# A change to a kernel

A Trainium2 kernel in raw Bass for eight cores. Each change is traced through the code before it is run; then its result is given, and at the end why.

## The inputs

From the reference program:

~~~python
kernel_name = 'mk_adj_resnorm_d1_adj_r2_5cf552'
_drawn_inputs = setup_inputs
def setup_inputs(seed: int=0):
    np.random.seed(seed)
    _w = jnp.asarray
    def _rec_inputs():
        import jax
        import jax.numpy as jnp
        _gk = jax.random.key(seed)
        x = 7.22e-05 + 1 * jax.random.normal(jax.random.fold_in(_gk, 1), (8, 1024, 512), jnp.float32)
        _a = jax.random.bernoulli(jax.random.fold_in(_gk, 2), 0.00390625, (1024, 1024))
        _a = jnp.logical_or(_a, jnp.eye(1024, dtype=bool))
        _af = _a.astype(jnp.float32)
        adj = _af
        return (x, adj)
    x, adj = _rec_inputs()
    def _L0_gnn_setup():
        import jax, jax.numpy as jnp
        import numpy as np
        EPS = 1e-08
        def _row_stochastic_causal(A, causal_mask):
            A = A * causal_mask
            deg = jnp.maximum(A.sum(axis=-1, keepdims=True), EPS)
            return A / deg
        key = jax.random.key(seed)
        k = jax.random.split(key, 5)
        B, N, D = (4, 1024, 512)
        s = 1.0 / np.sqrt(D)
        h = jax.random.normal(k[0], (B, N, D), dtype=jnp.float32)
        W_lang = jax.random.normal(k[1], (D, D), dtype=jnp.float32) * s
        W_grav = jax.random.normal(k[2], (D, D), dtype=jnp.float32) * s
        W_V = jax.random.normal(k[3], (D, D), dtype=jnp.float32) * s
        W_O = jax.random.normal(k[4], (D, D), dtype=jnp.float32) * s
        causal_mask = jnp.tril(jnp.ones((N, N), dtype=jnp.float32))
        gate_logit = jnp.zeros((), jnp.float32)
        log_sigma = jnp.zeros((), jnp.float32)
        return {'h': h, 'causal_mask': causal_mask, 'W_lang': W_lang, 'W_grav': W_grav, 'W_V': W_V, 'W_O': W_O, 'gate_logit': gate_logit, 'log_sigma': log_sigma}
    _L0_gnn_all = _L0_gnn_setup()
    _L0_gnn_in = {k: v for k, v in _L0_gnn_all.items() if k in ('W_lang', 'W_grav', 'W_V', 'W_O', 'gate_logit', 'log_sigma')}
    del _L0_gnn_all
    return {'x': x, 'adj': adj, 'L0_gnn_W_lang': _L0_gnn_in['W_lang'], 'L0_gnn_W_grav': _L0_gnn_in['W_grav'], 'L0_gnn_W_V': _L0_gnn_in['W_V'], 'L0_gnn_W_O': _L0_gnn_in['W_O'], 'L0_gnn_gate_logit': _L0_gnn_in['gate_logit'], 'L0_gnn_log_sigma': _L0_gnn_in['log_sigma']}
def setup_inputs(seed=0):
    import zlib
    import numpy as np
    out = dict(_drawn_inputs(seed))
    spreads = {}
    factors = {}
    for name, (base, spread) in spreads.items():
        noise = np.random.default_rng([zlib.crc32(name.encode()), seed]).standard_normal(out[name].shape)
        drawn = base * np.exp(spread * noise) if base else spread * noise
        out[name] = jnp.asarray(drawn.astype(out[name].dtype))
    for name, factor in factors.items():
        out[name] = (out[name] * factor).astype(out[name].dtype)
    return out
~~~

## The kernel

This version passes the check below. Parts that the changes do not touch are left out, as marked.

~~~python
from contextlib import ExitStack
import concourse.bass as bass
from concourse import mybir
P = 128
F32 = mybir.dt.float32
F16 = mybir.dt.float16
U32 = mybir.dt.uint32
ALU = mybir.AluOpType
ACT = mybir.ActivationFunctionType
AX_X = mybir.AxisListType.X
CORES = 8
EPS = 1e-8
LN_EPS = 1e-5
K_SCALE = 2.0 ** 13
TOP = 4.0
EXPONENT = 0x7F800000
BANK = 512
BANKS = 8
DMA = 16
HI, LO = 0, 1
L, G = 0, 1
WL, WG, WV, WO, WVO = range(5)
def program(nc, x, xT, adj, WlT, Wg_blocks, Wv, WoT, gate_logit, log_sigma, y):
    N, D = x.shape
    NT = N // P
    DC = D // P
    HALVES = N // BANK
    UPPER = NT * (NT - 1) // 2
    DIAG = 2 * UPPER
    row_base = [sum(NT - 1 - r for r in range(i)) for i in range(NT)]
    HALF = NT // 2
    halves = [slice(h * BANK, (h + 1) * BANK) for h in range(HALVES)]
    x_pieces = [(0, c, c + 1) for c in range(DC)] + [(1, c, c + 2) for c in range(0, DC, 2)]
    w_pieces = [(WL, c, c + 1) for c in range(DC)]
    w_pieces += [(n, c, c + 2) for n in (WG, WV, WO) for c in range(0, DC, 2)]
    w_pieces.append((WVO, 0, DC))
    pieces_of = [[p for p, piece in enumerate(w_pieces) if piece[0] == n] for n in range(5)]
    setup_jobs = [("raw", (L, c, 0)) for c in range(DC)] + [("z", (L, c, 1)) for c in range(DC)]
    setup_jobs += [("z", (G, c, h)) for h in (1, 0) for c in range(DC)] + [("wvo", i) for i in range(DC)]
    SETUP = len(setup_jobs)
    RAW = DC
    G_FROM = 2 * DC
    ZS = 4 * DC
    def zs_to(n):
        return min(n + 1, ZS)
    SETUP_BANKS = 7
    TOP_BANK = 7
    top_after = {11: "vo"}
    w_top_after = {8: (WV,), 9: (WO,)}
    scale_after = {11: ("vo", WV, WO + 1)}
    hi_after = {3: pieces_of[WG], 11: pieces_of[WV], 12: pieces_of[WO]}
    tops = {name: n + 1 for n, name in enumerate(("l", "x", "g", "vo", "wvo"))}
    scales = tops
    LAST = NT - 1
    GRAM_BANKS = (2, 0)
    V_FIRST = 3
    v_before = [(3,), (5,)] + [()] * (NT - 2)
    v_around = [(4,), (6,), (7,)] + [()] * (NT - 3)
    KT_SLOTS = 4
    out_in_row = [()] * 3 + [(0,), (1,), (2,), (3,), (4,)]
    residual_in_row = [()] * 4 + [(0,), (1,), (2,), (3,)]
    normalise_in_row = [()] * 5 + [(0,), (1,), (2,)]
    out_banks = [4, 5] * (NT // 2)
    def rest(in_row):
        return range(in_row[LAST][-1] + 1, NT)
    with ExitStack() as ctx:
        def sb(name, shape, dt=F32):
            return ctx.enter_context(nc.sbuf_tensor(name, shape, dt))
        def signal(name):
            return ctx.enter_context(nc.semaphore(name))
        banks = ctx.enter_context(nc.psum_tensor("banks", [P, BANKS, BANK], F32))
        gram = [banks[:, b:b + 2, :].rearrange("p b n -> p (b n)") for b in GRAM_BANKS]
        proj = [banks[:, 4, :], banks[:, 5, :]]
        row_ps = [banks[:, 6, :], banks[:, 7, :]]
        deg_ps = banks[:, 6, 0:2]
        dinv_ps = banks[:, 6, 2:4]
        spread_ps = banks[:, 7, 0:2 * P]
        mask = sb("mask", [P, NT * NT, P])
        wl = sb("wl", [P, 2, DC, D], F16)
        wg = sb("wg", [P, 2, DC, D], F16)
        wvo = sb("wvo", [P, 2, DC, D], F16)
        ident = sb("ident", [P, P])
        xT32 = sb("xT32", [P, HALVES, DC, BANK])
        xs = sb("xs", [P, 2, DC, N], F16)
        z = [sb("zl", [P, 2, DC, N], F16), sb("zg", [P, 2, DC, N], F16)]
        vo = sb("vo", [P, 2, NT, D], F16)
        low_l = sb("low_l", [P, HALF * NT + HALF * HALF, P])
        low_g_late = sb("low_g_late", [P, HALF * HALF, P])
        acc = [sb("acc_l", [P, LAST, P]), sb("acc_g", [P, LAST, P])]
        rn_b = sb("rn_b", [P, N])
        nsq_b = sb("nsq_b", [P, N])
        rmask = sb("rmask", [P, N - P])
        a_row = sb("a_row", [P, 2, N - P])
        e_row = sb("e_row", [P, 2, N - P])
        coef_b = sb("coef_b", [P, 2, P])
        k_row = sb("k_row", [P, 2, N - P], F16)
        wpart = sb("wpart", [P, 3, DC])
        wmax = sb("wmax", [P, 5])
        wtop = sb("wtop", [P, 5])
        wscale = sb("wscale", [P, 5])
        wtmp = sb("wtmp", [P, 6])
        xpart = sb("xpart", [P, len(x_pieces)])
        xmax = sb("xmax", [P, 1])
        xtop = sb("xtop", [P, 1])
        sx = sb("sx", [P, 1])
# ... lines 106 to 130 left out
        x_loaded = [signal(f"x_piece{n}_loaded") for n in range(len(x_pieces))]
        wl_loaded = [signal(f"wl{c}_loaded") for c in range(DC)]
        w_loaded = {n: [signal(f"w{n}_half{h}_loaded") for h in range(2)] for n in (WG, WV, WO)}
        scalars_loaded = signal("scalars_loaded")
        mask_loaded = signal("mask_loaded")
        rows_loaded = signal("rows_loaded")
        turned = [[signal(f"row{i}_{part}_turned") for i in range(LAST)] for part in ("hi", "lo")]
        y_stored = signal("y_stored")
        proj_ready = signal("proj_ready")
        top_spread = signal("top_spread")
        gram_ready = [signal("gram_l_ready"), signal("gram_g_ready")]
# ... lines 142 to 144 left out
        out_ready = signal("out_ready")
        x_hi = [signal(f"x_half{h}_hi") for h in range(HALVES)]
        fraw_ready = signal("fraw_ready")
        w_hi = signal("w_hi")
        scalars_exp = signal("scalars_exp")
        proj_hi = signal("proj_hi")
# ... lines 151 to 159 left out
        top_found = signal("top_found")
        scale_ready = signal("scale_ready")
        w_lo = signal("w_lo")
        proj_drained = signal("proj_drained")
# ... lines 164 to 178 left out
        vec_link = signal("vec_link")
# ... lines 180 to 182 left out
        wl_scaled = signal("wl_scaled")
        wl_lo = signal("wl_lo")
        x_scaled = signal("x_scaled")
        x_lo = [signal(f"x_half{h}_lo") for h in range(HALVES)]
        mask_ready = signal("mask_ready")
        norm_ready = signal("norm_ready")
# ... lines 189 to 195 left out
        def flat(t, axes):
            return t[:].rearrange(axes)
        rows = flat(xs, "p h c n -> p (h c n)").bitcast(F32).rearrange("p (t d) -> p t d", t=NT)
        low_g_first = flat(xT32, "p h c n -> p (h c n)").rearrange("p (s q) -> p s q", q=P)
        low_blocks = [(low_l[:, 0:HALF * NT, :], low_l[:, HALF * NT:, :]), (low_g_first, low_g_late[:])]
        def low_row(k, i):
            if i < HALF:
                return low_blocks[k][0][:, i * NT + i + 1:(i + 1) * NT, :]
            i -= HALF
            return low_blocks[k][1][:, i * HALF + i + 1:(i + 1) * HALF, :]
        def low_columns(k, i):
            runs = [(slice(0, min(i + 1, HALF)), low_blocks[k][0][:, i:min(i, HALF - 1) * NT + i + 1:NT, :])]
            if i >= HALF:
                runs.append((slice(HALF, i + 1),
                             low_blocks[k][1][:, i - HALF:(i - HALF) * HALF + i - HALF + 1:HALF, :]))
            return runs
        def low_diagonal(k):
            return [(slice(0, HALF), low_blocks[k][0][:, 0:(HALF - 1) * (NT + 1) + 1:NT + 1, :]),
                    (slice(HALF, NT), low_blocks[k][1][:, 0:HALF * HALF:HALF + 1, :])]
        def mask_up(i):
            return mask[:, row_base[i]:row_base[i] + LAST - i, :]
        def mask_low(i):
            return mask[:, UPPER + row_base[i]:UPPER + row_base[i] + LAST - i, :]
        def tiles(row):
            return row.rearrange("p (t q) -> p t q", q=P)
        def gram_cols(i):
            if i < HALF:
                return slice((i + 1) * P, N)
            start = i % 2 * BANK
            return slice(start, start + (LAST - i) * P)
        low_l_flat = flat(low_l, "p s q -> p (s q)")
        w32 = [low_l_flat[:, n * DC * D:(n + 1) * DC * D].rearrange("p (c e) -> p c e", c=DC) for n in (WL, WG, WV)]
        w32 += [flat(vo, "p h t d -> p (h t d)").bitcast(F32)[:, 0:DC * D].rearrange("p (c e) -> p c e", c=DC),
                flat(low_g_late, "p s q -> p (s q)").rearrange("p (c e) -> p c e", c=DC)]
        def in_parts(t):
            return t.rearrange("p (h c e) -> p h c e", h=2, c=DC)
        wv_s = in_parts(low_l_flat.bitcast(F16)[:, 0:2 * DC * D])
        wo_s = in_parts(flat(vo, "p h t d -> p (h t d)")[:, 2 * DC * D:4 * DC * D])
        w_split = [wl, wg, wv_s, wo_s, wvo]
        kt = [flat(w, "p h c e -> p (h c e)").rearrange("p (s h t q) -> p s h t q", s=2, h=2, t=NT)[:, s]
              for w in (wl, wg) for s in range(2)]
        assert len(kt) == KT_SLOTS
        def kt_part(i, part, columns):
            return kt[i % KT_SLOTS][:, part, columns, :]
        last_in_bank = [max(n for n in range(SETUP) if n % SETUP_BANKS == b) for b in range(SETUP_BANKS)]
        def setup_bank(n):
            return banks[:, n % SETUP_BANKS, :]
        def z_part(k, part, c, h):
            return z[k][:, part, c, halves[h]]
        def top_ps(column):
            return banks[:, TOP_BANK, column * P:(column + 1) * P]
# ... lines 247 to 251 left out
        def _(sp):
            for c in range(DC):
                sp.dma_start(w32[WL][:, c, :], WlT[c * P:(c + 1) * P, :]).then_inc(wl_loaded[c], DMA)
            sp.wait_ge(x_loaded[-2], DMA)
            for n, src in ((WG, Wg_blocks.rearrange("c p d e -> p c (d e)")),
                           (WV, Wv.rearrange("(c p) e -> p c e", p=P)), (WO, WoT.rearrange("(c p) e -> p c e", p=P))):
                for h in range(2):
                    chunks = slice(h * DC // 2, (h + 1) * DC // 2)
                    sp.dma_start(w32[n][:, chunks, :], src[:, chunks, :]).then_inc(w_loaded[n][h], DMA)
            sp.dma_start(gate[:], gate_logit.broadcast_to([P, 1])).then_inc(scalars_loaded, DMA)
            sp.dma_start(lsig[:], log_sigma.broadcast_to([P, 1])).then_inc(scalars_loaded, DMA)
            sp.dma_start(mask[:], adj).then_inc(mask_loaded, DMA)
            def turn(i, part):
                sp.wait_ge((k_hi_ready, k_lo_ready)[part], i + 1)
                if i >= KT_SLOTS:
                    sp.wait_ge(out_ready, i - KT_SLOTS + 1)
                sp.dma_start_transpose(kt_part(i, part, slice(i + 1, NT)),
                                       k_row[:, part, 0:(LAST - i) * P]).then_inc(turned[part][i], DMA)
            def store(i):
                sp.wait_ge(y_ready, i + 1)
                sp.dma_start(y_rows[i], rows[:, i, :]).then_inc(y_stored, DMA)
            for i in range(NT):
                if i < LAST:
                    turn(i, HI)
                    turn(i, LO)
                for r in normalise_in_row[i]:
                    store(r)
            for r in rest(normalise_in_row)[:-1]:
                store(r)
            for n, cols in enumerate(halves_of_d):
                sp.wait_ge(y_half_ready, n + 1)
                sp.dma_start(y_rows[LAST][:, cols], rows[:, LAST, cols]).then_inc(y_stored, DMA)
            sp.wait_ge(y_stored, DMA * (NT + 1))
        @block.tensor
        def _(pe):
            def three_passes(out, left, right, done, x_half=None, w_part=None, right_part=None, between=None):
                passes = [(c, a, b) for a, b in ((HI, HI), (HI, LO), (LO, HI)) for c in range(DC)]
                if x_half is not None:
                    passes = [(c, a, b) for c in range(DC) for a, b in ((HI, HI), (LO, HI), (HI, LO))]
                for n, (c, a, b) in enumerate(passes):
                    if x_half is not None and a == HI:
                        pe.wait_ge((x_hi, x_lo)[b][x_half], c + 1)
                    if w_part is not None and (a, b) == (HI, HI) and c == 0:
                        pe.wait_ge(w_hi, w_part + 1)
                    if w_part is not None and (a, b) == (LO, HI) and c == 0:
                        pe.wait_ge(w_lo, w_part - DC + 1)
                    if right_part is not None and n in (0, DC):
                        pe.wait_ge((w_hi, w_lo)[n // DC], right_part + 1 - (n // DC) * DC)
                    if between is not None:
                        between(n, len(passes))
                    last = nc.tensor.matmul(out, left(a, c), right(b, c), start=(n == 0), stop=(n == len(passes) - 1))
                if done is not None:
                    last.then_inc(done, 1)
            def bank_free(n):
                if setup_jobs[n][0] != "wvo":
                    pe.wait_ge(proj_drained, zs_to(n))
                else:
                    pe.wait_ge(proj_hi, n + 1)
            def v_job(t, between=None):
                if t < 2:
                    bank_free(last_in_bank[4 + t])
                else:
                    pe.wait_ge(proj_drained, ZS + t - 1)
                three_passes(proj[t % 2], lambda a, d: xs[:, a, d, t * P:(t + 1) * P],
                             lambda a, d: wvo[:, a, d, :], proj_ready, right_part=pieces_of[WVO][0] if t == 0 else None,
                             between=between)
            def spread(n, column, ready):
                pe.wait_ge(ready, 1)
                if n > 0:
                    pe.wait_ge(spread_read, HALVES * n)
                for h in range(HALVES):
                    for t in range(BANK // P):
                        col = column[:, h * BANK // P + t:h * BANK // P + t + 1]
                        last = nc.tensor.transpose(row_ps[h][:, t * P:(t + 1) * P], col.broadcast_to([P, P]), ident[:])
                    last.then_inc(spread_ready, 1)
            def gram_passes(pieces, tokens, k):
                for c in range(DC):
                    for n, (l, r) in enumerate(((HI, HI), (HI, LO), (LO, HI))):
                        for place, others in pieces:
                            last = nc.tensor.matmul(gram[k][:, place], z[k][:, l, c, tokens], z[k][:, r, c, others],
                                                    start=(c == 0 and n == 0), stop=(c == DC - 1 and n == 2))
                return last
            def diagonal(k):
                for b in range(HALVES):
                    bank_free(last_in_bank[GRAM_BANKS[k] + b])
                for t in range(NT):
                    if k == G and t == NT - 2:
                        spread_top("wvo")
                    cols = slice(t * P, (t + 1) * P)
                    last = gram_passes([(cols, cols)], cols, k)
                last.then_inc(gram_ready[k], 1)
            def gram_row(i, k):
                pe.wait_ge(gram_drained[k], i + 1 if i < HALF else i)
                place = gram_cols(i)
                pieces = [(max(place.start, h * BANK), min(place.stop, (h + 1) * BANK)) for h in range(HALVES)]
                shift = (i + 1) * P - place.start
                gram_passes([(slice(a, e), slice(a + shift, e + shift)) for a, e in pieces if a < e],
                            slice(i * P, (i + 1) * P), k).then_inc(gram_ready[k], 1)
            def degrees(i):
# ... lines 351 to 358 left out
                for k in (L, G):
                    tile = acc[k][:, i - 1, :] if i > 0 else low_blocks[k][0][:, 0, :]
                    last = nc.tensor.matmul(deg_ps[:, k:k + 1], tile, ones[:], start=True, stop=True)
                last.then_inc(deg_ready, 1)
            def spread_coef(i):
                pe.wait_ge(coef_ready, i + 1)
                if i > 0:
                    pe.wait_ge(coef_b_ready, i)
                    pe.wait_ge(low_l_scaled, i)
                for k in (L, G):
                    last = nc.tensor.transpose(spread_ps[:, k * P:(k + 1) * P],
                                               coef[:, i, k:k + 1].broadcast_to([P, P]), ident[:])
                last.then_inc(coef_spread, 1)
            def out_product(i, out, cols, between=None):
                left = kt[i % KT_SLOTS]
                passes = [(j, a, b) for a, b in ((HI, HI), (HI, LO), (LO, HI)) for j in range(NT)]
                for n, (j, a, b) in enumerate(passes):
                    if n == 0:
                        if i < LAST:
                            pe.wait_ge(turned[HI][i], DMA)
                        pe.wait_ge(low_hi, i + 1)
                    if n == 2 * NT:
                        if i < LAST:
                            pe.wait_ge(turned[LO][i], DMA)
                        pe.wait_ge(low_lo, i + 1)
                    if between is not None:
                        between(n, len(passes))
                    last = nc.tensor.matmul(out, left[:, a, j, :], vo[:, b, j, cols],
                                            start=(n == 0), stop=(n == len(passes) - 1))
                last.then_inc(out_ready, 1)
            def out_row(i, between=None):
                pe.wait_ge(proj_drained, ZS + NT)
                before = [r for r in range(i) if out_banks[r] == out_banks[i]]
                if before:
                    pe.wait_ge(out_drained, before[-1] + 1)
                if i < LAST:
                    out_product(i, banks[:, out_banks[i], :], slice(0, D), between)
                else:
                    pe.wait_ge(gram_drained[G], NT)
                    for part in range(2):
                        out_product(i, last_out[part][:, 0:D // 2], halves_of_d[part])
            def left_first_half():
                for d in range(DC):
                    pe.wait_ge(wl_loaded[d], DMA)
                    pe.wait_ge(x_loaded[d], DMA)
                    for c in range(DC):
                        last = nc.tensor.matmul(setup_bank(c), w32[WL][:, d, c * P:(c + 1) * P], xT32[:, 0, d, :],
                                                start=(d == 0), stop=(d == DC - 1))
                        if d == DC - 1:
                            last.then_inc(proj_ready, 1)
                        if (d, c) == (DC - 2, 1):
                            spread_top("l")
                        if (d, c) == (DC - 1, 1):
                            spread_top("x")
            def left_second_half():
                for d in range(DC):
                    for n, (a, b) in enumerate(((HI, HI), (LO, HI), (HI, LO))):
                        if b == HI:
                            pe.wait_ge((w_hi, wl_lo)[a], d + 1)
                        if a == HI:
                            pe.wait_ge((x_hi, x_lo)[b][1], d + 1)
                        for c in range(DC):
                            if (d, n) == (0, 0) and RAW + c >= SETUP_BANKS:
                                bank_free(RAW + c - SETUP_BANKS)
                            last = nc.tensor.matmul(setup_bank(RAW + c), wl[:, a, d, c * P:(c + 1) * P],
                                                    xs[:, b, d, halves[1]], start=(d == 0 and n == 0),
                                                    stop=(d == DC - 1 and n == 2))
                            if d == DC - 1 and n == 2:
                                last.then_inc(proj_ready, 1)
                        if (d, n) == (2, 0):
                            spread_top("g")
            def z_job(n, k, c, h):
                x_half = h if n == G_FROM + DC else None
                w_part = pieces_of[WG][c // 2] if n < G_FROM + DC else None
                three_passes(setup_bank(n), lambda a, d: wg[:, a, c, d * P:(d + 1) * P],
                             lambda a, d: xs[:, a, d, halves[h]], proj_ready, x_half=x_half, w_part=w_part)
            maxima_of = {"l": wmax[:, WL:WL + 1], "x": xmax[:], "g": wmax[:, WG:WG + 1], "vo": wmax[:, WV:WO + 1],
                         "wvo": wmax[:, WVO:WVO + 1]}
            def spread_top(name):
                maxima = maxima_of[name]
                pe.wait_ge(top_found, tops[name])
                for column in range(maxima.shape[1]):
                    last = nc.tensor.transpose(top_ps(column), maxima[:, column:column + 1].broadcast_to([P, P]), ident[:])
                last.then_inc(top_spread, 1)
            pe.wait_ge(ident_ready, 1)
            left_first_half()
            left_second_half()
            for n, (what, job) in enumerate(setup_jobs):
                if n < G_FROM:
                    continue
                bank_free(n - SETUP_BANKS)
                if what == "wvo":
                    if job == 0:
                        pe.wait_ge(w_lo, pieces_of[WO][-1] - DC + 1)
                    three_passes(setup_bank(n), lambda a, c: wv_s[:, a, c, job * P:(job + 1) * P],
                                 lambda a, c: wo_s[:, a, c, :], proj_ready)
                else:
                    z_job(n, *job)
                if n in top_after:
                    spread_top(top_after[n])
            pe.wait_ge(proj_drained, ZS)
            diagonal(G)
            diagonal(L)
            spread(0, nsq, nsq_ready)
            for t in range(V_FIRST):
                v_job(t)
            gram_row(0, G)
            spread(1, rn, rn_ready)
            for i in range(NT):
                def spreading(n, passes):
                    if n == passes // 2:
                        spread_coef(i)
                if i < LAST:
                    gram_row(i, L)
                degrees(i)
                if i + 1 < LAST:
                    gram_row(i + 1, G)
                for t in v_before[i]:
                    v_job(t)
                for t in v_around[i]:
                    v_job(t, between=spreading)
                for r in out_in_row[i]:
                    out_row(r, between=spreading)
            for r in rest(out_in_row):
                out_row(r)
        @block.scalar
        def _(act):
            for n, (h, c0, c1) in enumerate(x_pieces):
                start = (h * DC + c0) * P * BANK
                piece = xT[start:start + (c1 - c0) * P * BANK].rearrange("(p c n) -> p c n", p=P, c=c1 - c0)
                nc.scalar.dma_start(xT32[:, h, c0:c1, :], piece).then_inc(x_loaded[n], DMA)
            def split_x(h, c):
                scale = sx[:] if h == 1 else 1.0
                nc.scalar.activation(xs[:, HI, c, halves[h]], xT32[:, h, c, :], ACT.Identity,
                                     scale=scale).then_inc(x_hi[h], 1)
            def split_w(piece):
                n, c0, c1 = w_pieces[piece]
                nc.scalar.activation(w_split[n][:, HI, c0:c1, :], w32[n][:, c0:c1, :], ACT.Identity,
                                     scale=wscale[:, n:n + 1]).then_inc(w_hi, 1)
            def z_hi(n, job):
                act.wait_ge(proj_ready, n + 1)
                if n < RAW:
                    last = nc.scalar.activation(z_part(job[0], HI, *job[1:]), setup_bank(n), ACT.Identity, scale=fraw[:])
                else:
                    last = nc.scalar.copy(z_part(job[0], HI, *job[1:]), setup_bank(n))
                last.then_inc(proj_hi, 1)
            act.wait_ge(scale_ready, scales["l"])
            for piece in pieces_of[WL]:
                split_w(piece)
            act.wait_ge(scale_ready, scales["x"])
            for n, (what, job) in enumerate(setup_jobs):
                if n < RAW:
                    split_x(1, n)
                if n == 0:
                    nc.scalar.activation(fraw[:], sx[:], ACT.Identity, scale=wscale[:, WL:WL + 1]).then_inc(fraw_ready, 1)
                    act.wait_ge(fraw_ready, 1)
                if what == "wvo":
                    act.wait_ge(proj_ready, n + 1)
                    nc.scalar.copy(w32[WVO][:, job, :], setup_bank(n)).then_inc(proj_hi, 1)
                else:
                    z_hi(n, job)
                for piece in hi_after.get(n, ()):
                    if piece == pieces_of[WV][0]:
                        act.wait_ge(wl_scaled, DC)
                    name = {WG: "g", WV: "vo", WO: "vo"}[w_pieces[piece][0]]
                    act.wait_ge(scale_ready, scales[name])
                    split_w(piece)
                if RAW <= n < 2 * RAW:
                    act.wait_ge(x_scaled, n - RAW + 1)
                    split_x(0, n - RAW)
                if n == G_FROM:
                    act.wait_ge(scalars_loaded, 2 * DMA)
                    nc.scalar.activation(gtmp[:, 0:1], gate[:], ACT.Exp, scale=-1.0)
                    nc.scalar.activation(gtmp[:, 1:2], lsig[:], ACT.Exp).then_inc(scalars_exp, 1)
            def v_hi(t):
                act.wait_ge(proj_ready, SETUP + t + 1)
                nc.scalar.copy(vo[:, HI, t, :], proj[t % 2]).then_inc(proj_hi, 1)
            def diagonal_exponents():
                act.wait_ge(gram_drained[G], 1)
                for _, run in low_diagonal(G):
                    last = nc.scalar.activation(run, run, ACT.Exp, scale=bc[:, 3:4])
                last.then_inc(exp_done, 1)
            def exponent(i):
                act.wait_ge(gram_drained[G], i + 2)
                part = e_row[:, i % 2, 0:(LAST - i) * P]
                nc.scalar.activation(part, part, ACT.Exp, scale=bc[:, 3:4]).then_inc(exp_done, 1)
            def low_l_norms(i):
                act.wait_ge(gram_drained[L], i + 2)
                row = low_row(L, i)
                nc.scalar.activation(row, row, ACT.Identity, scale=rn[:, i:i + 1]).then_inc(low_l_ready, 1)
            def scale_exponent(i):
                act.wait_ge(coef_ready, i + 1)
                part = e_row[:, i % 2, 0:(LAST - i) * P]
                nc.scalar.activation(part, part, ACT.Identity, scale=coef[:, i, G:G + 1]).then_inc(e_scaled, 1)
            def copy_coef(i):
                act.wait_ge(coef_spread, i + 1)
                if i >= 2:
                    act.wait_ge(low_added, i - 1)
                nc.scalar.copy(coef_b[:, i % 2, :], spread_ps[:, G * P:(G + 1) * P]).then_inc(coef_b_ready, 1)
            def slot_free(i):
                if i >= KT_SLOTS:
                    act.wait_ge(out_ready, i - KT_SLOTS + 1)
            def row_hi(i):
                act.wait_ge(k_formed, i + 1)
                if i > 0:
                    act.wait_ge(turned[HI][i - 1], DMA)
                part = slice(0, (LAST - i) * P)
                nc.scalar.copy(k_row[:, HI, part], a_row[:, i % 2, part]).then_inc(k_hi_ready, 1)
            def low_column(i):
                slot_free(i)
                act.wait_ge(low_added, i + 1)
                for columns, run in low_columns(L, i):
                    last = nc.scalar.copy(kt_part(i, HI, columns), run)
                last.then_inc(low_hi, 1)
            def variance(i):
                act.wait_ge(out_drained, i + 1)
                nc.scalar.activation(nmean[:, i:i + 1], row_sum[:, i:i + 1], ACT.Identity, scale=-1.0 / D).then_inc(nmean_ready, 1)
                act.wait_ge(nmean_ready, i + 1)
                nc.scalar.activation(squares_of[:], rows[:, i, :], ACT.Square, bias=nmean[:, i:i + 1],
                                     accum_out=square_sum[:, i:i + 1]).then_inc(variance_ready, 1)
            def normalise(i):
                act.wait_ge(ln_ready, i + 1)
                nc.scalar.activation(rows[:, i, :], rows[:, i, :], ACT.Identity, scale=lnp[:, i, 1:2],
                                     bias=lnp[:, i, 2:3]).then_inc(y_ready, 1)
            act.wait_ge(scale_ready, scales["wvo"])
            split_w(pieces_of[WVO][0])
            v_hi(0)
# ... lines 586 to 618 left out
        def _(dve):
            links = [0]
            def link(ins):
                links[0] += 1
                ins.then_inc(vec_link, 1)
                dve.wait_ge(vec_link, links[0])
            def scale_from(out, top, tmp):
                link(nc.vector.tensor_scalar(tmp, top, 1e-30, 1.0 / TOP, ALU.max, ALU.mult))
                link(nc.vector.tensor_scalar(tmp.bitcast(U32), tmp.bitcast(U32), EXPONENT, None, ALU.bitwise_and))
                return nc.vector.reciprocal(out, tmp)
            def top_of(out, in_):
                return nc.vector.tensor_reduce(out, in_, AX_X, ALU.max, apply_absolute_value=True)
            def highest(out, parts):
                nc.vector.tensor_reduce(out, parts, AX_X, ALU.max).then_inc(top_found, 1)
            def shared_top(name, out):
                dve.wait_ge(top_spread, tops[name])
                for column in range(out.shape[1]):
                    last = nc.vector.tensor_reduce(out[:, column:column + 1], top_ps(column), AX_X, ALU.max)
                link(last)
            def x_top_piece(n):
                h, c0, c1 = x_pieces[n]
                dve.wait_ge(x_loaded[n], DMA)
                return top_of(xpart[:, n:n + 1], xT32[:, h, c0:c1, :].rearrange("p c n -> p (c n)"))
            def w_top(n):
                for h in range(2):
                    last = w_top_half(n, h)
                return last
            def w_top_half(n, h):
                dve.wait_ge(w_loaded[n][h], DMA)
                return top_of(wpart[:, n % 3, h:h + 1],
                              w32[n][:, h * DC // 2:(h + 1) * DC // 2, :].rearrange("p c e -> p (c e)"))
            def w_scale(name, n0, n1):
                cols = slice(n0, n1)
                shared_top(name, wtop[:, cols])
                scale_from(wscale[:, cols], wtop[:, cols], wtmp[:, cols]).then_inc(scale_ready, 1)
                dve.wait_ge(scale_ready, scales[name])
            def split_w(piece):
                dve.wait_ge(w_hi, piece + 1)
                n, c0, c1 = w_pieces[piece]
                nc.vector.scalar_tensor_tensor(w_split[n][:, LO, c0:c1, :], w32[n][:, c0:c1, :], wscale[:, n:n + 1],
                                               w_split[n][:, HI, c0:c1, :], ALU.mult, ALU.subtract).then_inc(w_lo, 1)
            def z_lo(n, job):
                dve.wait_ge(proj_hi, n + 1)
                lo, hi = z_part(job[0], LO, *job[1:]), z_part(job[0], HI, *job[1:])
                if n < RAW:
                    last = nc.vector.scalar_tensor_tensor(lo, setup_bank(n), fraw[:], hi, ALU.mult, ALU.subtract)
                else:
                    last = nc.vector.tensor_tensor(lo, setup_bank(n), hi, ALU.subtract)
                last.then_inc(proj_drained, 1)
            def split_x(c):
                dve.wait_ge(x_hi[1], c + 1)
                nc.vector.scalar_tensor_tensor(xs[:, LO, c, halves[1]], xT32[:, 1, c, :], sx[:], xs[:, HI, c, halves[1]],
                                               ALU.mult, ALU.subtract).then_inc(x_lo[1], 1)
            dve.wait_ge(ident_ready, 1)
            for c in range(DC):
                dve.wait_ge(wl_loaded[c], DMA)
                last = top_of(wpart[:, WL, c:c + 1], w32[WL][:, c, :])
                if c < DC - 1:
                    x_top_piece(c)
            link(last)
            highest(wmax[:, WL:WL + 1], wpart[:, WL, :])
            x_top_piece(DC - 1)
            w_scale("l", WL, WL + 1)
            x_top_piece(DC)
            link(x_top_piece(DC + 1))
            highest(xmax[:], xpart[:])
            shared_top("x", xtop[:])
            scale_from(sx[:], xtop[:], xtmp[:]).then_inc(scale_ready, 1)
            dve.wait_ge(scale_ready, scales["x"])
            for n in range(RAW):
                split_x(n)
                z_lo(n, setup_jobs[n][1])
                if n == 1:
                    w_top_half(WG, 0)
                if n == 2:
                    link(w_top_half(WG, 1))
                    highest(wmax[:, WG:WG + 1], wpart[:, WG % 3, 0:2])
            w_scale("g", WG, WG + 1)
            for piece in pieces_of[WG]:
                split_w(piece)
            for n, (what, job) in enumerate(setup_jobs):
                if n < RAW:
                    continue
                if what != "wvo":
                    z_lo(n, job)
                for weight_n in w_top_after.get(n, ()):
                    last = w_top(weight_n)
                    if weight_n == WO:
                        link(last)
                        nc.vector.tensor_reduce(wmax[:, WO:WO + 1], wpart[:, WO % 3, 0:2], AX_X, ALU.max)
                        highest(wmax[:, WV:WV + 1], wpart[:, WV % 3, 0:2])
                if n in scale_after:
                    w_scale(*scale_after[n])
                for piece in hi_after.get(n, ()):
                    split_w(piece)
                if n == G_FROM:
                    dve.wait_ge(scalars_exp, 1)
                    nc.vector.tensor_tensor(gtmp[:, 3:4], gtmp[:, 1:2], gtmp[:, 1:2], ALU.mult)
                    link(nc.vector.tensor_scalar(gtmp[:, 2:3], gtmp[:, 0:1], 1.0, None, ALU.add))
                    link(nc.vector.reciprocal(gtmp[:, 2:4], gtmp[:, 2:4]))
                    nc.vector.tensor_scalar(fixed[:, 0:1], gtmp[:, 2:3], K_SCALE, None, ALU.mult)
                    nc.vector.tensor_scalar(fixed[:, 1:2], gtmp[:, 2:3], -K_SCALE, K_SCALE, ALU.mult, ALU.add)
                if what == "wvo":
                    dve.wait_ge(proj_hi, n + 1)
                    last = top_of(wpart[:, WVO % 3, job:job + 1], w32[WVO][:, job, :])
            link(last)
            highest(wmax[:, WVO:WVO + 1], wpart[:, WVO % 3, :])
            w_scale("wvo", WVO, WVO + 1)
            def factors():
                link(nc.vector.tensor_scalar(wtmp[:, 5:6], wscale[:, WVO:WVO + 1], wscale[:, WV:WV + 1],
                                             wscale[:, WO:WO + 1], ALU.mult, ALU.mult))
                nc.vector.tensor_tensor(bc[:, 0:1], sx[:], wscale[:, WL:WL + 1], ALU.mult)
                nc.vector.tensor_tensor(bc[:, 1:2], sx[:], wscale[:, WG:WG + 1], ALU.mult)
                link(nc.vector.tensor_tensor(bc[:, 2:3], sx[:], wtmp[:, 5:6], ALU.mult))
                nc.vector.tensor_scalar(bc[:, 5:6], bc[:, 0:1], EPS, None, ALU.mult)
                link(nc.vector.reciprocal(bc[:, 6:8], bc[:, 1:3]))
                nc.vector.tensor_scalar(bc[:, 4:5], bc[:, 7:8], 1.0 / K_SCALE, None, ALU.mult)
                link(nc.vector.tensor_scalar(bc[:, 3:4], bc[:, 6:7], bc[:, 6:7], gtmp[:, 3:4], ALU.mult, ALU.mult))
            def squares(k, scratch):
                dve.wait_ge(gram_ready[k], 1)
                prod = tiles(scratch[:].rearrange("p s n -> p (s n)")[:, 0:N])
                eye = ident[:].unsqueeze(1).broadcast_to([P, NT, P])
                link(nc.vector.tensor_tensor(prod, tiles(gram[k]), eye, ALU.mult))
                return nc.vector.tensor_reduce(sq[:, k, :], prod, AX_X, ALU.add)
            def unspread(n, to):
                for h in range(HALVES):
                    dve.wait_ge(spread_ready, HALVES * n + h + 1)
                    nc.vector.tensor_copy(to[:, h * BANK:(h + 1) * BANK], row_ps[h]).then_inc(spread_read, 1)
            def v_lo(t):
                dve.wait_ge(proj_hi, SETUP + t + 1)
                nc.vector.tensor_tensor(vo[:, LO, t, :], proj[t % 2], vo[:, HI, t, :],
                                        ALU.subtract).then_inc(proj_drained, 1)
            def low_l_diagonal():
                for t, run in low_diagonal(L):
                    last = nc.vector.scalar_tensor_tensor(run, tiles(gram[L])[:, t, :], 0.0,
                                                          mask[:, DIAG + t.start:DIAG + t.stop, :], ALU.max, ALU.mult)
                last.then_inc(gram_drained[L], 1)
            def diagonal_distances():
                for t, run in low_diagonal(G):
                    for n in range(HALF):
                        i = t.start + n
                        last = nc.vector.scalar_tensor_tensor(run[:, n, :], gram[G][:, i * P:(i + 1) * P], nsq[:, i:i + 1],
                                                              nsq_b[:, i * P:(i + 1) * P], ALU.add, ALU.add)
                last.then_inc(gram_drained[G], 1)
            def low_g_diagonal():
                dve.wait_ge(exp_done, 1)
                for t, run in low_diagonal(G):
                    last = nc.vector.scalar_tensor_tensor(run, run, 1.0, mask[:, DIAG + t.start:DIAG + t.stop, :],
                                                          ALU.min, ALU.mult)
                last.then_inc(low_g_ready, 1)
            def distances(i):
                dve.wait_ge(gram_ready[G], i + 2)
                nc.vector.scalar_tensor_tensor(e_row[:, i % 2, 0:(LAST - i) * P], gram[G][:, gram_cols(i)], nsq[:, i:i + 1],
                                               nsq_b[:, (i + 1) * P:], ALU.add, ALU.add).then_inc(gram_drained[G], 1)
            def mask_g(i):
                dve.wait_ge(exp_done, i + 2)
                row = tiles(e_row[:, i % 2, 0:(LAST - i) * P])
                nc.vector.scalar_tensor_tensor(low_row(G, i), row, 1.0, mask_low(i), ALU.min,
                                               ALU.mult).then_inc(low_g_ready, 1)
                nc.vector.scalar_tensor_tensor(row, row, 1.0, mask_up(i), ALU.min, ALU.mult,
                                               accum_out=row_deg[:, i, G:G + 1]).then_inc(row_g_ready, 1)
            def mask_l(i):
                dve.wait_ge(gram_ready[L], i + 2)
                dve.wait_ge(rmask_ready, i + 1)
                row = tiles(gram[L][:, gram_cols(i)])
                nc.vector.scalar_tensor_tensor(tiles(a_row[:, i % 2, 0:(LAST - i) * P]), row, 0.0,
                                               tiles(rmask[:, 0:(LAST - i) * P]), ALU.max, ALU.mult,
                                               accum_out=row_deg[:, i, L:L + 1])
                nc.vector.scalar_tensor_tensor(low_row(L, i), row, 0.0, mask_low(i), ALU.max,
                                               ALU.mult).then_inc(gram_drained[L], 1)
            def coefficients(i):
                if i < LAST:
                    dve.wait_ge(gram_drained[L], i + 2)
                    dve.wait_ge(row_g_ready, i + 1)
                dve.wait_ge(deg_ready, i + 1)
                for k in (L, G):
                    last = nc.vector.tensor_scalar(total[:, i, k:k + 1], deg_ps[:, k:k + 1], row_deg[:, i, k:k + 1],
                                                   floor[:, i, k:k + 1], ALU.add, ALU.max)
                link(last)
                link(nc.vector.reciprocal(dinv_ps, total[:, i, :]))
                nc.vector.tensor_tensor(coef[:, i, :], dinv_ps, fixed[:, 0:2], ALU.mult).then_inc(coef_ready, 1)
            def form_k(i):
                dve.wait_ge(e_scaled, i + 1)
                part = slice(0, (LAST - i) * P)
                nc.vector.scalar_tensor_tensor(a_row[:, i % 2, part], a_row[:, i % 2, part], coef[:, i, L:L + 1],
                                               e_row[:, i % 2, part], ALU.mult, ALU.add).then_inc(k_formed, 1)
            def row_lo(i):
                dve.wait_ge(k_hi_ready, i + 1)
                if i > 0:
                    dve.wait_ge(turned[LO][i - 1], DMA)
                part = slice(0, (LAST - i) * P)
                nc.vector.tensor_tensor(k_row[:, LO, part], a_row[:, i % 2, part], k_row[:, HI, part],
                                        ALU.subtract).then_inc(k_lo_ready, 1)
            def scale_low(i):
                if i == 0:
                    dve.wait_ge(low_l_diag_ready, 1)
                else:
                    dve.wait_ge(low_l_ready, i)
                dve.wait_ge(coef_b_ready, i + 1)
                for t, run in low_columns(L, i):
                    factor = spread_ps[:, L * P:(L + 1) * P].unsqueeze(1).broadcast_to([P, t.stop - t.start, P])
                    last = nc.vector.tensor_tensor(run, run, factor, ALU.mult)
                last.then_inc(low_l_scaled, 1)
            def add_low(i):
                dve.wait_ge(low_l_scaled, i + 1)
                dve.wait_ge(low_g_scaled, i + 1)
                for (_, run), (_, other) in zip(low_columns(L, i), low_columns(G, i)):
                    last = nc.vector.tensor_tensor(run, run, other, ALU.add)
                last.then_inc(low_added, 1)
            def residual(i):
# ... lines 829 to 831 left out
                if i == 0:
                    dve.wait_ge(rows_loaded, DMA)
                for n, (src, cols) in enumerate(parts):
                    dve.wait_ge(out_ready, i + n + 1)
                    if i < LAST:
# ... lines 837 to 843 left out
                if i == LAST:
                    link(last)
                    nc.vector.bn_aggr(mv[:], stats[:].rearrange("p n s -> p (n s)")).then_inc(mv_ready, 1)
            dve.wait_ge(mask_ready, 1)
            factors()
            link(squares(G, e_row))
            nc.vector.tensor_scalar(nsq[:], sq[:, G, :], -0.5, None, ALU.mult).then_inc(nsq_ready, 1)
            dve.wait_ge(nsq_ready, 1)
# ... lines 852 to 858 left out
            dve.wait_ge(norm_ready, 1)
            link(nc.vector.tensor_scalar(norm[:], norm[:], bc[:, 5:6], None, ALU.max))
            nc.vector.reciprocal(rn[:], norm[:]).then_inc(rn_ready, 1)
            dve.wait_ge(rn_ready, 1)
# ... lines 863 to 900 left out
        def _(pool):
# ... lines 902 to 908 left out
            nc.gpsimd.affine_select(out=ident[:], in_=ident[:], compare_op=ALU.not_equal, fill=1.0, base=0,
                                    pattern=[[-1, P]], channel_multiplier=1).then_inc(ident_ready, 1)
            pool.wait_ge(scale_ready, scales["l"])
            for c in range(DC):
                nc.gpsimd.tensor_scalar(w32[WVO][:, c, :], w32[WL][:, c, :], wscale[:, WL:WL + 1], 1.0, ALU.mult,
                                        ALU.mult).then_inc(wl_scaled, 1)
            for c in range(DC):
                pool.wait_ge(wl_scaled, c + 1)
                pool.wait_ge(w_hi, pieces_of[WL][c] + 1)
                nc.gpsimd.tensor_tensor(wl[:, LO, c, :], w32[WVO][:, c, :], wl[:, HI, c, :],
                                        ALU.subtract).then_inc(wl_lo, 1)
            pool.wait_ge(proj_ready, RAW)
            pool.wait_ge(scale_ready, scales["x"])
            for c in range(DC):
                nc.gpsimd.tensor_scalar(xT32[:, 0, c, :], xT32[:, 0, c, :], sx[:], 1.0, ALU.mult,
                                        ALU.mult).then_inc(x_scaled, 1)
            for c in range(DC):
                pool.wait_ge(x_scaled, c + 1)
                pool.wait_ge(x_hi[0], c + 1)
                nc.gpsimd.tensor_tensor(xs[:, LO, c, halves[0]], xT32[:, 0, c, :], xs[:, HI, c, halves[0]],
                                        ALU.subtract).then_inc(x_lo[0], 1)
            pool.wait_ge(mask_loaded, DMA)
            for t in range(NT):
# ... lines 932 to 935 left out
            def masked_norms(i):
                pool.wait_ge(gram_drained[L], i + 1)
                row = slice(0, (LAST - i) * P)
                nc.gpsimd.tensor_tensor(rmask[:, row], mask_up(i).rearrange("p t q -> p (t q)"), rn_b[:, (i + 1) * P:],
                                        ALU.mult).then_inc(rmask_ready, 1)
# ... lines 941 to 954 left out
            def scale_low(i):
                pool.wait_ge(coef_b_ready, i + 1)
                for t, run in low_columns(G, i):
                    factor = coef_b[:, i % 2, :].unsqueeze(1).broadcast_to([P, t.stop - t.start, P])
                    last = nc.gpsimd.tensor_tensor(run, run, factor, ALU.mult)
                last.then_inc(low_g_scaled, 1)
            def split_low(i):
                pool.wait_ge(low_hi, i + 1)
                for columns, run in low_columns(L, i):
                    last = nc.gpsimd.tensor_tensor(kt_part(i, LO, columns), run, kt_part(i, HI, columns), ALU.subtract)
                last.then_inc(low_lo, 1)
            def layer_norm(i):
# ... lines 967 to 1009 left out
def kernel(x, adj, L0_gnn_W_lang, L0_gnn_W_grav, L0_gnn_W_V, L0_gnn_W_O, L0_gnn_gate_logit, L0_gnn_log_sigma):
# ... lines 1011 to 1014 left out
    B, N, D = x.shape
    assert B == CORES
    def blocks(w):
        return np.ascontiguousarray(np.asarray(w).reshape(D // P, P, D // P, P).transpose(0, 3, 2, 1))
    def x_by_pieces(rows):
        blocks_of_x = rows.reshape(N // BANK, BANK, D // P, P).transpose(0, 3, 2, 1)
        pieces = [blocks_of_x[0][:, c:c + 1] for c in range(D // P)]
        pieces += [blocks_of_x[1][:, c:c + 2] for c in range(0, D // P, 2)]
        return np.ascontiguousarray(np.concatenate([piece.reshape(-1) for piece in pieces]))
    NT = N // P
    tiles = np.asarray(adj).reshape(NT, P, NT, P).transpose(0, 2, 1, 3)
    pairs = [(i, j) for i in range(NT) for j in range(i + 1, NT)]
    adj_tiles = np.ascontiguousarray(np.stack(
        [tiles[i, j] for i, j in pairs] + [tiles[j, i].T for i, j in pairs] + [tiles[i, i].T for i in range(NT)], axis=1))
    shared = {
        "adj": adj_tiles,
# ... lines 1031 to 1043 left out
    args = [nc.dram_tensor(n, a.shape, mybir.dt.from_np(a.dtype), kind="ExternalInput").ap()
            for n, a in per_core[0].items()]
    y = nc.dram_tensor("y", (N, D), F32, kind="ExternalOutput").ap()
# ... lines 1047 to 1050 left out
~~~

## The check

Each version is built for the chip and then run in the instruction-level simulator with its race detector on. The run must end, and the outputs must be finite and agree with the reference within bounds. A version can fail by a data race, a semaphore race, a deadlock, NaN or inf, wrong values, a read of memory that it has not written, or a refusal by the build. The simulator fills memory that was never written with NaN and refuses most reads of bytes that still belong to an earlier tile.

## Change 1, to the kernel above

~~~diff
--- before.py
+++ after.py
@@ -46,7 +46,7 @@
     SETUP_BANKS = 7
     TOP_BANK = 7
     top_after = {11: "vo"}
-    w_top_after = {8: (WV,), 9: (WO,)}
+    w_top_after = {7: (WO,)}
     scale_after = {11: ("vo", WV, WO + 1)}
     hi_after = {3: pieces_of[WG], 11: pieces_of[WV], 12: pieces_of[WO]}
     tops = {name: n + 1 for n, name in enumerate(("l", "x", "g", "vo", "wvo"))}
@@ -408,25 +408,26 @@
                             last.then_inc(proj_ready, 1)
                         if (d, c) == (DC - 2, 1):
                             spread_top("l")
-                        if (d, c) == (DC - 1, 1):
+                        if (d, c) == (DC - 2, 3):
                             spread_top("x")
             def left_second_half():
-                for d in range(DC):
-                    for n, (a, b) in enumerate(((HI, HI), (LO, HI), (HI, LO))):
-                        if b == HI:
-                            pe.wait_ge((w_hi, wl_lo)[a], d + 1)
-                        if a == HI:
-                            pe.wait_ge((x_hi, x_lo)[b][1], d + 1)
-                        for c in range(DC):
-                            if (d, n) == (0, 0) and RAW + c >= SETUP_BANKS:
-                                bank_free(RAW + c - SETUP_BANKS)
-                            last = nc.tensor.matmul(setup_bank(RAW + c), wl[:, a, d, c * P:(c + 1) * P],
-                                                    xs[:, b, d, halves[1]], start=(d == 0 and n == 0),
-                                                    stop=(d == DC - 1 and n == 2))
-                            if d == DC - 1 and n == 2:
-                                last.then_inc(proj_ready, 1)
-                        if (d, n) == (2, 0):
-                            spread_top("g")
+                pairs = ((HI, HI), (LO, HI), (HI, LO))
+                order = [(0, n, c) for chunks in (range(DC - 1), range(DC - 1, DC)) for n in range(3) for c in chunks]
+                order += [(d, n, c) for d in range(1, DC) for n in range(3) for c in range(DC)]
+                for d, n, c in order:
+                    a, b = pairs[n]
+                    if c == 0 and b == HI:
+                        pe.wait_ge((w_hi, wl_lo)[a], d + 1)
+                    if c == 0 and a == HI:
+                        pe.wait_ge((x_hi, x_lo)[b][1], d + 1)
+                    if (d, n) == (0, 0) and RAW + c >= SETUP_BANKS:
+                        bank_free(RAW + c - SETUP_BANKS)
+                    last = nc.tensor.matmul(setup_bank(RAW + c), wl[:, a, d, c * P:(c + 1) * P], xs[:, b, d, halves[1]],
+                                            start=(d == 0 and n == 0), stop=(d == DC - 1 and n == 2))
+                    if d == DC - 1 and n == 2:
+                        last.then_inc(proj_ready, 1)
+                    if (d, n, c) == (1, 2, DC - 1):
+                        spread_top("g")
             def z_job(n, k, c, h):
                 x_half = h if n == G_FROM + DC else None
                 w_part = pieces_of[WG][c // 2] if n < G_FROM + DC else None
@@ -437,6 +438,8 @@
             def spread_top(name):
                 maxima = maxima_of[name]
                 pe.wait_ge(top_found, tops[name])
+                if name == "x":
+                    pe.wait_ge(scale_ready, scales["l"])
                 for column in range(maxima.shape[1]):
                     last = nc.tensor.transpose(top_ps(column), maxima[:, column:column + 1].broadcast_to([P, P]), ident[:])
                 last.then_inc(top_spread, 1)
@@ -677,25 +680,25 @@
                     x_top_piece(c)
             link(last)
             highest(wmax[:, WL:WL + 1], wpart[:, WL, :])
-            x_top_piece(DC - 1)
+            for n in range(DC - 1, DC + 2):
+                last = x_top_piece(n)
+            link(last)
+            highest(xmax[:], xpart[:])
             w_scale("l", WL, WL + 1)
-            x_top_piece(DC)
-            link(x_top_piece(DC + 1))
-            highest(xmax[:], xpart[:])
             shared_top("x", xtop[:])
             scale_from(sx[:], xtop[:], xtmp[:]).then_inc(scale_ready, 1)
             dve.wait_ge(scale_ready, scales["x"])
+            w_top_half(WG, 0)
             for n in range(RAW):
                 split_x(n)
                 z_lo(n, setup_jobs[n][1])
                 if n == 1:
-                    w_top_half(WG, 0)
-                if n == 2:
                     link(w_top_half(WG, 1))
                     highest(wmax[:, WG:WG + 1], wpart[:, WG % 3, 0:2])
             w_scale("g", WG, WG + 1)
             for piece in pieces_of[WG]:
                 split_w(piece)
+            w_top(WV)
             for n, (what, job) in enumerate(setup_jobs):
                 if n < RAW:
                     continue
~~~

### Trace

1. The hunks, in order.
- `w_top_after` becomes `{7: (WO,)}`: moves WO's maxima (`wpart`, `wmax`, `top_found`).
- `spread_top("x")` moves from (3,1) to (2,3) in `left_first_half`: bank 7, `top_spread`.
- `left_second_half` becomes one loop over `order`; chunk 3 of d=0 is issued after chunks 0 to 2 have had all three passes. Banks 4, 5, 6, 0; waits on `w_hi`, `wl_lo`, `x_hi[1]`, `x_lo[1]`, `proj_drained`. `spread_top("g")` moves to (1,2,3).
- `spread_top` gains a wait on `scale_ready` for "x".
- The vector stream finishes x's maxima before `w_scale("l", ...)`, moves `w_top_half(WG, 0)` before the RAW loop and the second half to n==1, and calls `w_top(WV)` after the WG splits.

2. Order of the top semaphores. The `highest` calls now run l, x, g, vo, wvo, matching `tops` 1 to 5. The vo call sits at n==7, after `w_scale("g", ...)`. The tensor stream spreads l, x, g, then vo after job 11, then wvo. `scale_ready` goes l=1, x=2, g=3, vo=4, wvo=5. Every one of these semaphores has a single incrementing engine, and each threshold corresponds to the same event as its name.

3. Bank 7 reuse between l and x. `top_ps(0)` is `banks[:, 7, 0:128]` for both. Previously `top_found` 2 came after the vector engine had read l's spread; now `highest(xmax[:], xpart[:])` comes before `w_scale("l", WL, WL + 1)`. Could the transpose for x overwrite or collide with the reduce for l? The Trainium skill's PSUM page makes a TensorE write with a VectorE access in one bank and quadrant a collision. The new `pe.wait_ge(scale_ready, scales["l"])` needs value 1, which `scale_from` posts after `link(last)` has waited for the reduce out of bank 7. The x transpose is therefore behind that read.

4. Does that wait close a cycle? On the tensor queue (2,1) issues `spread_top("l")`, needing `top_found` 1. The vector stream posts 1 from `wl_loaded[0..3]`, with `x_loaded[0..2]` consumed between, then waits `x_loaded[3..5]`, posts 2, and waits `top_spread` 1. That was posted at (2,1), with no dependence on x's maxima. It then posts `scale_ready` 1, so (2,3) continues and posts `top_spread` 2 for `shared_top("x", ...)`. The x loads are issued at the head of the scalar stream with no wait in front; before its weight loads the sync queue waits only on `x_loaded[-2]`, a load. No cycle.

5. x's partial maxima. The first loop covers n=0, 1, 2; the new loop covers `range(3, 6)`, that is 3, 4, 5. `x_pieces` has 4+2=6 entries, so all of `xpart` is written. `link(last)` is on piece 5, and the older pieces are earlier on the strict-FIFO vector queue. WL's own `link(last)` still precedes the first `highest`, with `last` not yet reassigned by the new loop. `xmax` is read only by the transpose behind `top_found` 2.

6. The `order` list with DC=4. First nine entries: (0,0,0..2), (0,1,0..2), (0,2,0..2). Then (0,0,3), (0,1,3), (0,2,3). Then d=1..3, each n with c=0..3. Total 9+3+36=48, as 4·3·4 before. Per bank the first visit is (0,0) with start set and the last is (3,2) with stop, so each of the four groups has one start and twelve products.

7. Waits guarded by `c == 0`. At (0,0,0): `w_hi` 1 and `x_hi[1]` 1. At (0,1,0): `wl_lo` 1. At (0,2,0): `x_lo[1]` 1. Does c=3 of d=0 run unguarded? Its three passes come later in the same queue and read chunk d=0 of `wl` and `xs`, already covered by those values. At (1,0,0) the thresholds become 2, through 4 at d=3. A middle trip, (2,1,0), waits `wl_lo` 3, as before. The product for each c uses columns of `wl[:, a, d]`, all written by the one piece d.

8. Bank 0. For c=3, job 7 uses bank 7%7=0, and `bank_free(0)` waits `proj_drained` 1. That guard runs at (0,0,3), before the start matmul. Value 1 is `z_lo(0)`, which itself waited for the scalar copy of bank 0 through `proj_hi` 1. Chunks 0 to 2 go to fresh banks 4, 5, 6 while jobs 0 to 3 drain from banks 0 to 3. Different banks, no collision.

9. Could the new position deadlock at (0,2,0)? It needs `split_x(0)` on the vector queue, now behind `w_top_half(WG, 0)`, which waits only on a load. `split_x(0)` needs `x_hi[1]` 1, posted by the scalar stream before `z_hi(0)`. `z_hi(0..3)` need `proj_ready` 1..4, all posted by `left_first_half`. It proceeds.

10. `spread_top("g")` at (1,2,3) needs `top_found` 3, now posted at n==1 after `z_lo(1)` and both WG halves. `z_lo(1)` needs `proj_hi` 2, which depends on no later matmul. (1,2,0) needs `x_lo[1]` 2 from `split_x(1)`, earlier than that post. The vector stream goes on through n=2, 3 and only then waits `top_spread` 3. Bank 7's read for x precedes `top_found` 3 through its `link`. The scalar stream blocks after job 3 on `scale_ready` 3, but (2,...) and (3,...) need only its first four splits, already done, and g has been spread. Does the earlier transpose disturb the open groups? `first_mm` clears one bank, 7; the groups sit in 4, 5, 6, 0.

11. WG partials: `wpart[:, 1, 0]` is written before the loop, `wpart[:, 1, 1]` at n==1 with a `link`, then `highest` reads 0:2. Several vector instructions, among them linked ones of `split_x` order, stand between the first write and the read.

12. WV and WO. `w_top(WV)` writes `wpart[:, 2, 0:2]` after the WG splits. WG's splits need `w_hi` 5 and 6, posted once `scale_ready` 3 arrives. Its source `w32[WV]` is the third block of `low_l`, guarded by `w_loaded[WV]`, while `wv_s` overlays only the first block and is written from job 11. At n==7 `w_top(WO)` uses slot 3%3=0; WL's read of slot 0 ended before `top_found` 1. Correction to step 11: `split_x` carries no `link`; the cover is the strict FIFO queue and the link on the later half. The same holds for WV: `link(last)` on WO's second half stands after every earlier reduction and before both final reductions. `wmax` WO and WV are both written before or at `top_found` 4, and its reader is the vo transpose after job 11.

13. Is there a later clash from doing vo early? `scale_after` stays at 11: the vector stream waits `top_spread` 4 after `z_lo(11)`, and the tensor queue issues it after job 11 with `top_found` 4 already posted. `spread_top("vo")` writes bank 7 after g's read, since `top_found` 4 follows `w_scale("g", ...)` in the stream. `last` for the final WVO link is reassigned in the wvo jobs.

14. Forecast. The riskiest new access is the x transpose into bank 7 near the read of l's spread, and `pe.wait_ge(scale_ready, scales["l"])` orders it. The reordered matmuls keep their products, start flags and thresholds, and no wait cycle was found. Operands and memories are unchanged, and no buffer grows. The version is expected to pass.

Verdict before the run: it passes the check (chance of passing: 94 in 100).

### Result

The version passed the check. It also gave the right result on a Trainium2 chip.

## Why change 1 passed

A near version failed with a data race:

~~~text
PsumBankConflict: PSUM bank conflict (core 0): DVE READ(banks) and the earlier PE WRITE(banks) both use PSUM bank 7, partitions 0-31, and nothing orders them: the earlier instruction is PE instruction #14 and engine DVE is only synchronized with PE instructions through #11.
Prior Instruction I-143 :  PE Matmult wait:S[top_found]>=2 out=[dt.float32@banks_set+3584:[[4096, 128], [1, 128]]] in=[dt.float32@ident_set:[[128, 128], [1, 128]], dt.float32@xmax_set:[[1, 128], [0, 128]]] start_tensor_calc=True stop_tensor_calc=True is_transpose=True tile_size=(128, 128) tile_position=(0, 0)  update:S[top_spread]++1
[cut]
~~~

From that version to this one:

~~~diff
--- before.py
+++ after.py
@@ -439,4 +439,6 @@
                 maxima = maxima_of[name]
                 pe.wait_ge(top_found, tops[name])
+                if name == "x":
+                    pe.wait_ge(scale_ready, scales["l"])
                 for column in range(maxima.shape[1]):
                     last = nc.tensor.transpose(top_ps(column), maxima[:, column:column + 1].broadcast_to([P, P]), ident[:])
~~~

The tight place is PSUM bank 7. `top_ps(0)` gives the same 128 columns to the spreads of "l" and "x". After the change `highest(xmax[:], xpart[:])` posts `top_found` 2 before `w_scale("l", WL, WL + 1)` reads l's spread, so `top_found` no longer says that the vector engine is done with bank 7. In the kernel before the change it did: there `highest(xmax[:], ...)` stood after `w_scale("l", ...)`, whose `link(last)` follows the read.

The new `pe.wait_ge(scale_ready, scales["l"])` restores the order. `scale_ready` reaches 1 only from `scale_from`, after `shared_top` has passed `link(last)` on its reduce.

The near version lacks exactly that wait. Its message names a DVE read and PE instruction #14, a transpose of `xmax_set` waiting only on `S[top_found]>=2`, both in bank 7, with DVE synchronized only through PE #11. The DVE instruction is not named, but the count of the tensor queue fixes it. Four products for each of the first two chunks and two of the third make 10, so l's transpose is #11; two more products follow, and x's transpose is #14. The read therefore stands after the wait for `top_spread` 1 and before the wait for 2, and the only read of `banks` there is the reduce in `shared_top` for "l". The deciding rule, that a TensorE write and a VectorE read of one bank and quadrant must be ordered, is in the Trainium skill's PSUM page and in the message.

The wait closes no cycle: l's spread is issued earlier, at `(DC - 2, 1)`, and x's remaining maxima need only loads.

The trace in hindsight. Step 3 decided it: it found that `top_found` 2 now precedes l's read of bank 7 and named the wait that closes the gap. Step 4 rightly showed that this wait makes no cycle.

Step 11 was false at "linked ones of `split_x` order": `split_x` has no `link`; step 12 corrected it.

The recounts of 48 matmuls, of banks 4, 5, 6, 0 and of the thresholds hold. The pass settles the doubts about deadlock in steps 4, 9 and 10 for this build. Step 2's single incrementing engine and step 5's only reader of `xmax` can be checked in the printed lines alone, since parts of the engine streams are left out.

To carry over. When a change posts a "maximum found" signal earlier, check whether that signal was also what kept the next TensorE write out of a PSUM bank the vector engine had still to read, and whether another wait now does so.
